# A change to a kernel

A Trainium2 kernel in raw Bass for eight cores. Each change is traced through the code before it is run; then its result is given, and at the end why.

## The inputs

The reference program's inputs, by name, type and shape, before any split over the cores:

~~~text
L0_attn_x: float32 [2, 1024, 128]
L0_attn_qkv_w: float32 [128, 384]
L0_attn_qkv_b: float32 [384]
L0_attn_w1w: float32 [128, 64]
L0_attn_w2w: float32 [128, 64]
L0_attn_r1w: float32 [128, 64]
L0_attn_r2w: float32 [128, 64]
L0_attn_memv_w: float32 [128, 128]
L0_attn_memv_b: float32 [128]
L0_attn_memg_w: float32 [128, 16]
L0_attn_memg_b: float32 [16]
L0_attn_mem_scale: float32 [16]
L0_attn_out_w: float32 [128, 128]
L0_attn_out_b: float32 [128]
L0_ffn_Wg: float32 [128, 8]
L0_ffn_W1: float32 [8, 128, 512]
L0_ffn_b1: float32 [8, 512]
L0_ffn_W2: float32 [8, 512, 128]
L0_ffn_b2: float32 [8, 128]
L1_attn_q_w: float32 [128, 128]
L1_attn_q_b: float32 [128]
L1_attn_k_w: float32 [128, 128]
L1_attn_k_b: float32 [128]
L1_attn_v_w: float32 [128, 128]
L1_attn_v_b: float32 [128]
L1_attn_o_w: float32 [128, 128]
L1_attn_o_b: float32 [128]
L1_ffn_ln1_g: float32 [128]
L1_ffn_ln1_b: float32 [128]
L1_ffn_Wqkv: float32 [128, 384]
L1_ffn_bqkv: float32 [384]
L1_ffn_Wo: float32 [128, 128]
L1_ffn_bo: float32 [128]
L1_ffn_ln2_g: float32 [128]
L1_ffn_ln2_b: float32 [128]
L1_ffn_gate_w: float32 [128, 8]
L1_ffn_W1: float32 [8, 128, 512]
L1_ffn_b1: float32 [8, 512]
L1_ffn_W2: float32 [8, 512, 128]
L1_ffn_b2: float32 [8, 128]
L1_ffn_rW1: float32 [128, 512]
L1_ffn_rb1: float32 [512]
L1_ffn_rW2: float32 [512, 128]
L1_ffn_rb2: float32 [128]
L1_ffn_coef_w: float32 [128, 2]
L1_ffn_coef_b: float32 [2]
~~~

## The kernel

This version passes the check below. Parts that the changes do not touch are left out, as marked.

~~~python
from contextlib import ExitStack
import numpy as np
import concourse.bass as bass
from concourse import mybir
ALU = mybir.AluOpType
ACT = mybir.ActivationFunctionType
AX_X = mybir.AxisListType.X
F32 = mybir.dt.float32
BF16 = mybir.dt.bfloat16
F32R = mybir.dt.float32r
P = 128
BATCH, SEQ, DIM = 2, 1024, 128
TB = SEQ // P
NT = BATCH * TB
HEADS, DH = 16, DIM // 16
WIN = 32
PADDED = SEQ + 2 * WIN
SPAN = P + 2 * WIN
# ... lines 19 to 21 left out
BLK = 512
CORES = 8
SHARES = CORES // BATCH
QT = TB // SHARES
ALL, OWN, QUARTER = range(NT), range(TB), range(TB, TB + QT)
CAPACITY = 2 * 2 * BATCH * SEQ // EXPERTS
PARTS = 3
# ... lines 29 to 35 left out
LINE = 6
# ... lines 37 to 40 left out
PAIRS = [(0, 1), (0, 2), (0, 3), (1, 2), (1, 3), (2, 3)]
Q_PART = [0, 0, 1, 0, 2, 1]
K_PART = [0, 1, 0, 2, 0, 1]
WARM = 96
# ... lines 45 to 48 left out
CONST_COLS = {"ident": P, "quarter": SHARES, "rank": EXPERTS, "pair_sum": CHUNKS * HEADS, "gather": GATHER,
              "gather_window": 2 * GATHER}
MASK_COLS = {"ident": P, "before": P, "ones": P, "own_first": P, "foreign_first": P, "later_key": P, "later_query": P,
# ... lines 52 to 59 stand in the diff
    out, at = {}, 0
    for name, n in cols.items():
# ... lines 62 to 68 left out
        self.kind = kind
        self.batches = BATCH if kind == "causal" else 1
        self.jobs = self.batches * HEADS // 2
        self.key_tiles = range(self.batches * TB)
        self.normed = range(QUARTER.stop) if kind == "quarter" else self.key_tiles
        self.out_tiles = QUARTER if kind == "quarter" else self.key_tiles
# ... lines 75 to 106 left out
        self.R, self.S = len(self.steps), 2 * len(self.steps)
        self.V, self.U = len(self.products), len(self.units)
        self.rows_step = min(self.R - 1, 2)
        self.halves = [self.width(s % self.R) // BLK for s in range(self.S)]
        self.before = [sum(self.halves[:s]) for s in range(self.S + 1)]
# ... lines 112 to 204 left out
def build(nc, d, out):
    co, nconst = offsets(CONST_COLS)
    mo, nmask = offsets(MASK_COLS)
    CAUSAL, FULL, WINDOW, SHARE = (Mode(kind) for kind in ("causal", "full", "window", "quarter"))
    with ExitStack() as ctx:
        def sb(name, shape, dt=F32):
            return ctx.enter_context(nc.sbuf_tensor(name, shape, dt))
        def ps(name, shape):
            return ctx.enter_context(nc.psum_tensor(name, shape, F32))
        def sem(name):
            return ctx.enter_context(nc.semaphore(name))
# ... lines 216 to 219 left out
        X = sb("X", [P, NT, DIM])
        LX = sb("LX", [P, NT, DIM])
        XN = sb("XN", [P, NT, DIM])
        XT = sb("XT", [P, BATCH, PADDED])
# ... lines 224 to 226 left out
        rstd = sb("rstd", [P, NT])
        const = sb("const", [P, nconst])
# ... lines 229 to 252 stand in the diff
        f1_qkv = sb("f1_qkv", [P, 3 * DIM])
        f1_out = sb("f1_out", [P, DIM])
        LX_all = LX[:, :, :].rearrange("p t c -> p (t c)")
# ... lines 256 to 267 left out
        pick2b = sb("pick2b", [P, NT, EXPERTS], BF16)
        s1 = sb("s1", [P, 12, NT])
# ... lines 270 to 277 stand in the diff
        rest = sb("rest", [P, BLK])
        QS = [[sb(f"QS_{k}_{hh}", [STACK, SEQ], BF16) for hh in range(2)] for k in range(2)]
        KS = [[sb(f"KS_{k}_{hh}", [STACK, PADDED], BF16) for hh in range(2)] for k in range(2)]
        V = sb("V", [P, BATCH * HEADS, TB, DH])
        attention_only = ExitStack()
        VW_all = attention_only.enter_context(nc.sbuf_tensor("VW", [P, 3 * NT * HEADS * LINE], F32))
        AOT = attention_only.enter_context(nc.sbuf_tensor("AOT", [P, NT * P], F32))
        attention_only.close()
        experts_only = ExitStack()
        XS = [experts_only.enter_context(nc.sbuf_tensor(f"XS_{m}", [P, NT * P // BLK, BLK], F32R)) for m in range(2)]
        W1S = [[experts_only.enter_context(nc.sbuf_tensor(f"W1S_{k}_{m}", [P, FFN], F32R)) for m in range(2)] for k in range(2)]
        experts_only.close()
# ... lines 290 to 297 stand in the diff
        negrest = sb("negrest", [P, 2, TB])
        negparts = sb("negparts", [P, 2, TB, PARTS], BF16)
        rden = sb("rden", [P, 4, 2])
        AO = sb("AO", [P, TB, BATCH * HEADS, DH])
        pts = hidden_all[:, :, :, :].rearrange("p k c b -> p (k c b)")\
            .rearrange("p (t g h c) -> p t g h c", t=NT, g=4, h=HEADS)
        n_line = NT * HEADS * LINE
# ... lines 305 to 310 stand in the diff
        n_group = 4 * HEADS * PHI
        phiW, phiR = ([a.rearrange("p (t f) -> p t f", t=4) for a in bufs] for bufs in (
            (XN[:, :, :].rearrange("p t c -> p (t c)")[:, 0:n_group], LX_all[:, 0:n_group], AOT[:, 0:n_group], hid[:, 0:n_group]),
# ... lines 314 to 318 left out
        gates = sb("gates", [P, NT, HEADS])
        row_wide = sb("row_wide", [P, HEADS + 2])
        scale16, coef_b = row_wide[:, 0:HEADS], row_wide[:, HEADS:HEADS + 2]
# ... lines 322 to 328 left out
        set_up = sem("set_up")
        consts_done = sem("consts_done")
        vec_done = sem("vec_done")
        v_ready, v_free = sem("v_ready"), sem("v_free")
        s_ready, s_free = sem("s_ready"), sem("s_free")
        dve_step, pool_step = sem("dve_step"), sem("pool_step")
        var_ready, std_ready = sem("var_ready"), sem("std_ready")
        xn_ready, xt_ready = sem("xn_ready"), sem("xt_ready")
# ... lines 337 to 354 left out
        ot_ready, gathered, o_free = sem("ot_ready"), sem("gathered"), sem("o_free")
        v_in_place = sem("v_in_place")
# ... lines 357 to 374 stand in the diff
            (b2_0[0:EXPERTS, :], d["L0_ffn_b2"]),
            (vec_rows[0:32, :], d["L0_ffn_b1"].rearrange("e (c p) -> (e c) p", p=P)),
# ... lines 377 to 382 left out
            (vec_rows[76:77, :], d["L1_ffn_ln2_g"].unsqueeze(0)),
            (vec_rows[77:78, :], d["L1_ffn_ln2_b"].unsqueeze(0)),
            (vec_rows[78:79, :], d["L1_attn_q_b"].unsqueeze(0)),
# ... lines 386 to 409 stand in the diff
            (a1_raw[:, 1, :], d["L1_attn_k_w"]),
# ... lines 411 to 423 stand in the diff
            at = WIN + t % TB * P + shift
            return XT[:, t // TB, at:at + P]
# ... lines 426 to 438 left out
        def tiles_of(a, tiles):
            return a[:, tiles[0]:tiles[-1] + 1]
        projection_items = []
# ... lines 442 to 444 left out
        def pair_products(engine, lines, dst, g):
# ... lines 446 to 448 left out
            for a in range(LINE):
                n = LINE - a
                ins = engine.tensor_tensor(out[:, :, at:at + n], line[:, :, a:LINE],
# ... lines 452 to 465 stand in the diff
            return engine.tensor_tensor(lines, lines, rnorm[which][:, ts, :].rearrange("p t h -> p (t h)").unsqueeze(2)
                                        .broadcast_to([P, TB * HEADS, LINE]), ALU.mult)
        block = ctx.enter_context(nc.Block())
        @block.sync
        def _(sp):
            n = Count()
            for q, quad in enumerate(quads(ALL)):
                sp.dma_start(tiles_of(X, quad), tiles_of(x_tok, quad)).then_inc(x_loaded[q], 16)
            sp.wait_ge(set_up, 1)
            for dst, src in LOADS[:FIRST]:
                sp.dma_start(dst, src).then_inc(first_loaded, 16)
            for dst, src in LOADS[FIRST:]:
                sp.dma_start(dst, src).then_inc(loaded, 16)
            def experts(layer, tiles):
                w1, w2 = d[f"L{layer}_ffn_W1"], d[f"L{layer}_ffn_W2"]
                nblk = len(quads(tiles))
                for e in range(EXPERTS + layer):
                    k = e % 2
                    if e < EXPERTS:
                        first, second = w1[e], w2[e]
                    else:
                        first, second = d["L1_ffn_rW1"], d["L1_ffn_rW2"]
# ... lines 488 to 544 left out
            sp.dma_start(out_tok, tiles_of(X, QUARTER)).then_inc(out_stored, 16)
            sp.wait_ge(out_stored, 16)
        @block.gpsimd
        def _(pool):
            n = Count()
            def link(ins):
                n.step += 1
                ins.then_inc(pool_step, 1)
                pool.wait_ge(pool_step, n.step)
            for t in (b2_0, b2_1, vec_rows):
                ins = pool.memset(t[:, :], 0.0)
                if t is not vec_rows:
                    link(ins)
            ins.then_inc(set_up, 1)
# ... lines 559 to 565 stand in the diff
            link(ins)
            for k in range(2):
# ... lines 568 to 573 stand in the diff
                    pool.memset(QS[k][hh][:, :], 0.0)
                    ins = pool.memset(KS[k][hh][:, :], 1.0 if k == 0 and hh == 0 else 0.0)
            link(ins)
            pool.sem_inc(set_up, 1)
# ... lines 578 to 589 stand in the diff
                link(ins)
            def copy_v(mode, j, k):
                if mode.kind == "window":
# ... lines 593 to 596 left out
            def run(mode, j, k, events):
# ... lines 598 to 600 left out
                for what, s, prev in events:
                    jj = j - 1 if prev else j
                    if what == "split":
# ... lines 604 to 608 left out
                        pool.tensor_tensor(parts[2], negrest[:, s, 0:tq], parts[1], ALU.subtract).then_inc(negparts_ready, 1)
# ... lines 610 to 612 left out
            def attention(mode):
                n.vp += len(mode.key_tiles) // (2 if mode.kind == "window" else 4)
                pool.wait_ge(v_in_place, n.vp)
                copy_v(mode, 0, 0)
                copy_v(mode, 1, 1)
                def job(j, k, events):
                    if mode is CAUSAL and 0 <= j < NT // 4:
                        pair_products(pool, Lw, phiW[j], j).then_inc(phiw_ready, 1)
                    run(mode, j, k, events)
                run_jobs(mode, job)
# ... lines 623 to 632 stand in the diff
            def v_bank():
                k = n.v
                n.v += 1
                pe.wait_ge(v_free, k + 1)
                return pV[k % 2]
            def s_bank():
                k = n.s
                n.s += 1
                pe.wait_ge(s_free, k + 1)
                return pO[k % 2][:, :]
            def turn4(src):
# ... lines 644 to 646 left out
                ins.then_inc(s_ready, 1)
# ... lines 648 to 669 left out
                        pe.matmul(bank[:, 0:len(tiles) * EXPERTS], M("before"),
                                  tiles_of(pick, tiles).rearrange("p t e -> p (t e)"),
                                  start=True, stop=False, skip_group_check=True)
# ... lines 673 to 728 left out
            def experts(layer, tiles):
# ... lines 730 to 733 left out
                for m, (e, b) in enumerate(units):
# ... lines 735 to 741 left out
                    if m:
                        k, first = units[m - 1][0] % 2, units[m - 1][1] == 0
# ... lines 744 to 750 left out
            def project(mode):
# ... lines 752 to 754 left out
                projection_items.append(n.v)
                for which, b, at, width, _ in mode.projections:
# ... lines 757 to 785 stand in the diff
                n.slot += 1
# ... lines 787 to 806 left out
            def score_part(mode, k, s, half, o):
# ... lines 808 to 818 left out
                causal = mode.kind == "causal"
# ... lines 820 to 946 left out
            def attention(mode):
                pe.wait_ge(v_free, n.v + 2)
                pe.wait_ge(s_free, n.s + 2)
                pe.wait_ge(v_in_place, n.vp)
# ... lines 951 to 957 left out
            def out_proj(mode):
# ... lines 959 to 963 left out
                for quad in quads(mode.out_tiles):
                    n.aot += 1
# ... lines 966 to 1014 stand in the diff
                    if n.u == 0:
                        turn_weights()
# ... lines 1017 to 1024 stand in the diff
                    project(arg)
# ... lines 1026 to 1031 left out
        def _(act):
            n = Count()
            act.sem_inc(s_free, 2)
            act.sem_inc(gelu_done, FC)
            act.sem_inc(exp_done, RING)
            act.wait_ge(first_loaded, 16 * FIRST)
            act.activation(masks[:, :], mask_in[:, :], ACT.Copy).then_inc(consts_done, 1)
            def s_take():
                k = n.s
                n.s += 1
                act.wait_ge(s_ready, k + 1)
                return pO[k % 2][:, :]
# ... lines 1044 to 1047 left out
            def norm_turn(tiles, gb=None):
                deviation(tiles)
                for quad in quads(tiles):
                    bank = s_take()[:, 0:len(quad) * P]
                    dst = cols_of(quad)
# ... lines 1053 to 1079 left out
            def gelus(u, w, k):
                act.wait_ge(y_done, u + 1)
                for c in range(FC):
                    act.wait_ge(h_ready, FC * u + (c + 1))
                    act.activation(hidden[u % 2][:, c, 0:w], pU[c][:, 0:w], ACT.Gelu,
                                   bias=bias1[k][:, c:c + 1]).then_inc(gelu_done, 1)
# ... lines 1086 to 1097 left out
            def project(mode):
# ... lines 1099 to 1104 left out
                for m, (which, b, at, width, _) in enumerate(mode.projections):
                    bias = a["kb"] if which else a["qb"]
                    act.wait_ge(v_ready, v0 + m + 1)
# ... lines 1108 to 1125 stand in the diff
                        dst = V[:, b * HEADS:(b + 1) * HEADS, t:t + 4, 0:DH].rearrange("p h t d -> p t h d")
                        act.activation(dst, bank[:, :].rearrange("p (t h d) -> p t h d", t=4, h=HEADS), ACT.Copy)\
# ... lines 1128 to 1133 stand in the diff
                    jj = j - 1 if prev else j
                    if what == "scores":
# ... lines 1136 to 1141 left out
                        if half == 0 and j >= back:
                            act.wait_ge(values_done, n.p + products * (j - back) + (mode.V * hh + done))
                        act.activation(PT[mode.buffer(k, step)][:, half * BLK:(half + 1) * BLK], pS[at % RING], ACT.Exp,
                                       scale=SCALE).then_inc(exp_done, 1)
                    elif what == "take":
                        act.wait_ge(values_done, n.p + products * jj + mode.V * (s + 1))
                        w = BLK // 2 if mode.kind == "window" else mode.TQ // 2 * P
                        act.activation(OT[s][:, 0:w], pO[s][:, 0:w], ACT.Copy).then_inc(ot_ready, 1)
                    elif what == "rows":
# ... lines 1151 to 1153 left out
                        act.activation(QS[k if prev else 1 - k][s][MAXROW:MAXROW + PARTS, 0:mode.QW],
                                       rows[:, 0:mode.QW], ACT.Copy).then_inc(rows_ready, 1)
# ... lines 1156 to 1162 left out
            def out_proj(mode):
                for quad in quads(mode.out_tiles):
                    bank = s_take()
                    act.activation(AOT[:, quad[0] * P:(quad[-1] + 1) * P], bank[:, 0:len(quad) * P], ACT.Copy)\
# ... lines 1167 to 1184 stand in the diff
                    act.wait_ge(norm_in, which + 1)
                    act.activation(norm[:, :, :], norm[:, :, :], ACT.Sqrt).then_inc(norm_out, 1)
            def memory_gate():
                act.wait_ge(sig_in, 2)
                act.activation(score_in[:, :, :], score_in[:, :, :], ACT.Sigmoid).then_inc(sig_out, 1)
            def turn_weights():
                bank = s_take()
                act.activation(vec[:, :], bank[:, 0:P], ACT.Copy).then_inc(s_free, 1)
                bank = s_take()
                act.activation(a1_w[:, :, :].rearrange("p a b -> p (a b)"), bank[:, :], ACT.Copy).then_inc(s_free, 1)
                act.wait_ge(s_free, n.s + 2)
                act.sem_inc(vec_done, 2)
# ... lines 1197 to 1222 left out
        def _(dve):
            n = Count()
            def link(ins):
                n.step += 1
                ins.then_inc(dve_step, 1)
                dve.wait_ge(dve_step, n.step)
            def v_take():
                k = n.v
                n.v += 1
                dve.wait_ge(v_ready, k + 1)
                return pV[k % 2]
# ... lines 1234 to 1375 left out
            def project(mode):
                for which, b, at, width, last in mode.projections:
# ... lines 1378 to 1381 left out
                    bias = a["kb"] if which else a["qb"]
                    n.first += 1
                    dve.wait_ge(first_part, n.first)
                    dve.scalar_tensor_tensor(left, bank, vec[:, bias:bias + 1], cols[0], ALU.add, ALU.subtract)\
                       .then_inc(v_free, 1)
                    dve.wait_ge(v_free, n.v + 2)
                    link(dve.tensor_copy(cols[1], left))
# ... lines 1389 to 1394 stand in the diff
                c = 0
                for what, s, prev in events:
# ... lines 1397 to 1399 left out
                    if what == "max":
# ... lines 1401 to 1403 left out
                        if mode.kind == "window":
                            src = bank[:, 0:2 * SPAN].rearrange("p (m s) -> p m s", m=2)
                            dst = negmax2[:, hh, t:t + 2, 0]
                        else:
                            src, dst = bank[:, 0:w], negmax2[:, hh, t, at // BLK:at // BLK + 1]
                        dve.tensor_reduce(dst, src, AX_X, ALU.max, negate=True).then_inc(a_free, 1)
# ... lines 1410 to 1438 left out
                    elif what == "norm":
# ... lines 1440 to 1445 left out
                        dve.reciprocal(rden[:, 0:nb, :], o[:, :, :, DH]).then_inc(dve_step, 1)
# ... lines 1447 to 1451 left out
            def attention(mode):
                if mode.kind in ("causal", "window"):
                    link(dve.memset(negmax2[:, :, :, 1], 3e38))
                def job(j, k, events):
                    if mode is CAUSAL and j in (1, 4, 8):
                        g = (1, 4, 8).index(j) + 1
                        pair_products(dve, Lr, phiR[g % 2], g).then_inc(phir_ready, 1)
                    n.step += run(mode, j, k, events, n.step)
                run_jobs(mode, job)
                n.a += 2 * mode.U * mode.jobs
# ... lines 1462 to 1467 stand in the diff
                    if mode.kind in ("full", "quarter"):
                        dve.tensor_tensor(x1, bank, lx4, ALU.add).then_inc(v_free, 1)
                        dve.wait_ge(v_free, n.v + 2)
                        link(dve.scalar_tensor_tensor(x4, x1, 0.5, x4, ALU.mult, ALU.add))
                    else:
# ... lines 1473 to 1492 stand in the diff
                    link(dve.tensor_reduce(norm[:, :, :].rearrange("p t h -> p (t h)"),
                                           squares[:, :, :, :].rearrange("p t h c -> p (t h) c"), AX_X, ALU.add))
                    dve.tensor_scalar(norm[:, :, :], norm[:, :, :], 1e-24, None, ALU.max).then_inc(norm_in, 1)
                    dve.wait_ge(norm_out, m + 1)
                    recip = dve.reciprocal(rnorm[which][:, :, :], norm[:, :, :])
                    if which == 0:
                        recip.then_inc(rnorm_ready, 1)
                        dve.wait_ge(rnorm_ready, 1)
                    else:
                        link(recip)
                for half in range(2):
                    ins = scale_lines(dve, Lr, 1, half)
                link(ins)
                pair_products(dve, Lr, phiR[0], 0).then_inc(phir_ready, 1)
# ... lines 1507 to 1529 left out
            dve.sem_inc(v_free, 2)
            dve.sem_inc(y_free, 2)
            dve.sem_inc(y_done, 2)
            dve.sem_inc(a_free, 2)
            dve.sem_inc(o_free, 2)
            for kind, arg in PLAN:
                if kind == "moe":
                    layer_norm(X, XN, ALL)
# ... lines 1538 to 1550 stand in the diff
                    if arg is CAUSAL:
                        memory()
# ... lines 1553 to 1578 left out
    at = np.arange(P)
# ... lines 1580 to 1610 left out
    valid = np.zeros((1, PADDED), np.float32)
# ... lines 1612 to 1620 left out
    for core in range(CORES):
# ... lines 1622 to 1631 left out
~~~

## The check

Each version is built for the chip and then run in the instruction-level simulator with its race detector on. The run must end, and the outputs must be finite and agree with the reference within bounds. A version can fail by a data race, a semaphore race, a deadlock, NaN or inf, wrong values, a read of memory that it has not written, or a refusal by the build. The simulator fills memory that was never written with NaN and refuses most reads of bytes that still belong to an earlier tile. The race detector takes semaphore waits and drains, with what follows from them, as order. Queue order serves between TensorE's matmuls and transposes, except in the row-tile case below; on another engine it does not order a compute instruction's write after an earlier compute instruction's read, whatever the distance. It also counts as data races, when nothing orders them, two engines on one PSUM bank and 32-partition quadrant, reads included; two matmuls from different row tiles of one tiling mode into one bank and quadrant; and two Pool instructions in which different Q7 cores both read or both write the same 16 partitions, the cores being counted from each operand's start partition. A wait on an engine's compute instruction covers its earlier compute instructions. Most reads of SBUF or PSUM bytes last written under another tensor's name are refused, padding included.

## Change 1, to the kernel above

~~~diff
--- before.py
+++ after.py
@@ -52,8 +52,11 @@
              "window_keys": SPAN, "window_queries": WQ}
 VEC = {"f0_b1": 0, "f1_b1": 32, "rb1": 64, "a0_b": 68, "f1_b": 71, "ln1_g": 74, "ln1_b": 75, "ln2_g": 76,
        "ln2_b": 77, "a1_qb": 78, "a1_kb": 79}
-ROW = {"a0_vb": (0, 128), "f1_vb": (128, 128), "a1_vb": (256, 128), "a0_ob": (384, 128), "f1_ob": (512, 128),
-       "a1_ob": (640, 128), "memv_b": (768, 128), "memg_b": (896, 16), "mem_scale": (912, 16), "coef_b": (928, 2)}
+TOK = {"v": (0, DIM), "lines": (DIM, 3 * 4 * HEADS), "mem": (DIM + 3 * 4 * HEADS, DIM + HEADS)}
+TOK_W = 2 * DIM + 3 * 4 * HEADS + HEADS
+MEM_W = DIM + HEADS
+GROUPS = [(1, 3, 0), (2, 2, 3), (3, 1, 5)]
+PLACE = [0, 3, 5, 1, 4, 2]
 def quads(tiles):
     return [tiles[at:at + 4] for at in range(0, len(tiles), 4)]
 def offsets(cols):
@@ -229,24 +232,24 @@
         masks = sb("masks", [P, nmask], BF16)
         mask_in = LX[:, :, :].rearrange("p t c -> p (t c)")[:, 0:nmask]
         assert nmask <= 1536
-        valid = sb("valid", [1, PADDED])
         vec_rows = sb("vec_rows", [P, P])
         vec = sb("vec", [P, P])
-        row = sb("row", [1, 930])
         b2_0 = sb("b2_0", [WARM, DIM])
         b2_1 = sb("b2_1", [WARM, DIM])
         def C(name):
             return const[:, co[name][0]:co[name][0] + co[name][1]]
         def M(name):
             return masks[:, mo[name][0]:mo[name][0] + mo[name][1]]
-        def R(name):
-            return row[0:1, ROW[name][0]:ROW[name][0] + ROW[name][1]]
         ident, identb = C("ident"), M("ident")
-        a0_qkv = sb("a0_qkv", [P, 3 * DIM])
+        a0_qk = sb("a0_qk", [P, 2 * DIM])
         a0_out = sb("a0_out", [P, DIM])
-        lines_w = sb("lines_w", [P, 4, 4 * HEADS])
-        mem_w = sb("mem_w", [P, HEADS + DIM])
-        memg_w, memv_w = mem_w[:, 0:HEADS], mem_w[:, HEADS:HEADS + DIM]
+        a0_tok = sb("a0_tok", [P, TOK_W])
+        w1_line = sb("w1_line", [P, 4 * HEADS])
+        out_bias = sb("out_bias", [P, 3, DIM])
+        mem_bias = sb("mem_bias", [P, MEM_W])
+        a1_vb = sb("a1_vb", [P, DIM])
+        vb_wide = sb("vb_wide", [P, 2, P])
+        in_window = sb("in_window", [P, 2])
         gate_w = sb("gate_w", [P, EXPERTS + WARM])
         f0_gate, f1_gate = gate_w[:, 0:EXPERTS], gate_w[:, EXPERTS:2 * EXPERTS]
         coef_w = gate_w[:, 2 * EXPERTS:2 * EXPERTS + 2]
@@ -270,8 +273,9 @@
         coef2 = sb("coef2", [P, NT, 2])
         coefe = sb("coefe", [P, NT, 2])
         coef = sb("coef", [P, EXPERTS + 1, NT])
-        memval = sb("memval", [P, NT, DIM])
-        memval_rows = memval[0:WARM].rearrange("e t c -> e (t c)")
+        mem_tok = sb("mem_tok", [P, NT, MEM_W])
+        memval = mem_tok[:, :, 0:DIM]
+        memval_rows = mem_tok[0:WARM].rearrange("e t c -> e (t c)")
         coefT = memval_rows[0:EXPERTS + 1, :]
         Qp = [sb(f"Qp_{k}", [P, BATCH, SEQ], BF16) for k in range(PARTS)]
         Kp = [sb(f"Kp_{k}", [P, BATCH, PADDED], BF16) for k in range(PARTS)]
@@ -290,8 +294,10 @@
         ctx.enter_context(nc.sbuf_tensor("attention_or_experts", [P, 3 * NT * HEADS * LINE + NT * P], F32))
         VW = VW_all[:, 0:BATCH * HEADS * 2 * TB * DH].rearrange("p (b u d) -> p b u d", b=BATCH * HEADS, u=2 * TB)
         VJ = [sb(f"VJ_{k}", [P, 2, 2 * TB, QUAD]) for k in range(2)]
-        PT = [Qp[k][:, :, :].rearrange("p b t -> p (b t)").bitcast(F32) for k in range(PARTS)] + [sb("PT", [P, SEQ])[:, :]]
-        OT = [sb(f"OT_{k}", [P, BLK]) for k in range(2)]
+        PT_own = sb("PT", [P, SEQ])
+        PT = [Qp[k][:, :, :].rearrange("p b t -> p (b t)").bitcast(F32) for k in range(PARTS)] + [PT_own[:, :]]
+        OT_both = sb("OT", [P, 2 * BLK])
+        OT = [OT_both[:, k * BLK:(k + 1) * BLK] for k in range(2)]
         zeros = sb("zeros", [P, QUAD])
         negmax2 = sb("negmax2", [P, 2, TB, 2])
         negmax = sb("negmax", [P, 2, TB])
@@ -305,6 +311,7 @@
         Lw, Lr, sq = (VW_all[:, k * n_line:(k + 1) * n_line].rearrange("p (t h c) -> p t h c", t=NT, h=HEADS)
                       for k in range(3))
         prod = [sb(f"prod_{k}", [P, NT, HEADS]) for k in range(2)]
+        prods_read = [a[:, 0:3 * NT * HEADS] for a in (PT_own, OT_both)]
         norm = sb("norm", [P, NT, HEADS])
         rnorm = [sb(f"rnorm_{k}", [P, NT, HEADS]) for k in range(2)]
         hid = hidden_all[:, :, :, :].rearrange("p k c b -> p (k c b)")
@@ -357,18 +364,19 @@
         first_part = sem("first_part")
         ao_ready, aot_ready = sem("ao_ready"), sem("aot_ready")
         pts_ready = sem("pts_ready")
+        bias_wide, out_bias_ready, biased = sem("bias_wide"), sem("out_bias_ready"), sem("biased")
         sq_ready, norm_in, norm_out, rnorm_ready = sem("sq_ready"), sem("norm_in"), sem("norm_out"), sem("rnorm_ready")
         phiw_ready, phir_ready = sem("phiw_ready"), sem("phir_ready")
         mem_ready, mem_taken = sem("mem_ready"), sem("mem_taken")
-        half_written = sem("half_written")
         sig_in, sig_out = sem("sig_in"), sem("sig_out")
         x_final, out_stored = sem("x_final"), sem("out_stored")
         x_tok = d["L0_attn_x"].rearrange("b (i p) c -> p (b i) c", p=P)
         out_tok = out.rearrange("(i p) c -> p i c", p=P)
+        def rows_of(name, n):
+            return d[name].unsqueeze(0).broadcast_to([P, n])
         LOADS = [
             (const[:, :], d["consts"][:, 0:nconst]),
             (mask_in[:, :], d["mask_consts"]),
-            (valid[:, :], d["valid"]),
             (f0_gate, d["L0_ffn_Wg"]),
             (f1_gate, d["L1_ffn_gate_w"]),
             (coef_w, d["L1_ffn_coef_w"]),
@@ -386,24 +394,23 @@
             (vec_rows[79:80, :], d["L1_attn_k_b"].unsqueeze(0)),
             (b2_1[0:EXPERTS, :], d["L1_ffn_b2"]),
             (b2_1[EXPERTS:EXPERTS + 1, :], d["L1_ffn_rb2"].unsqueeze(0)),
-            (R("a0_vb"), d["L0_attn_qkv_b"].unsqueeze(0)[:, 2 * DIM:3 * DIM]),
-            (R("f1_vb"), d["L1_ffn_bqkv"].unsqueeze(0)[:, 2 * DIM:3 * DIM]),
-            (R("a1_vb"), d["L1_attn_v_b"].unsqueeze(0)),
-            (R("a0_ob"), d["L0_attn_out_b"].unsqueeze(0)),
-            (R("f1_ob"), d["L1_ffn_bo"].unsqueeze(0)),
-            (R("a1_ob"), d["L1_attn_o_b"].unsqueeze(0)),
-            (R("memv_b"), d["L0_attn_memv_b"].unsqueeze(0)),
-            (R("memg_b"), d["L0_attn_memg_b"].unsqueeze(0)),
-            (R("mem_scale"), d["L0_attn_mem_scale"].unsqueeze(0)),
-            (R("coef_b"), d["L1_ffn_coef_b"].unsqueeze(0)),
-            (a0_qkv[:, :], d["L0_attn_qkv_w"]),
+            (out_bias[:, 0, :], rows_of("L0_attn_out_b", DIM)),
+            (out_bias[:, 1, :], rows_of("L1_ffn_bo", DIM)),
+            (out_bias[:, 2, :], rows_of("L1_attn_o_b", DIM)),
+            (mem_bias[:, 0:DIM], rows_of("L0_attn_memv_b", DIM)),
+            (mem_bias[:, DIM:MEM_W], rows_of("L0_attn_memg_b", HEADS)),
+            (a1_vb[:, :], rows_of("L1_attn_v_b", DIM)),
+            (scale16, rows_of("L0_attn_mem_scale", HEADS)),
+            (coef_b, rows_of("L1_ffn_coef_b", 2)),
+            (a0_qk[:, :], d["L0_attn_qkv_w"][:, 0:2 * DIM]),
+            (a0_tok[:, 0:DIM], d["L0_attn_qkv_w"][:, 2 * DIM:3 * DIM]),
             (a0_out[:, :], d["L0_attn_out_w"]),
-            (lines_w[:, 0, :], d["L0_attn_w2w"]),
-            (lines_w[:, 1, :], d["L0_attn_r1w"]),
-            (lines_w[:, 2, :], d["L0_attn_r2w"]),
-            (lines_w[:, 3, :], d["L0_attn_w1w"]),
-            (memv_w, d["L0_attn_memv_w"]),
-            (memg_w, d["L0_attn_memg_w"]),
+            (a0_tok[:, DIM:DIM + 4 * HEADS], d["L0_attn_w2w"]),
+            (a0_tok[:, DIM + 4 * HEADS:DIM + 8 * HEADS], d["L0_attn_r1w"]),
+            (a0_tok[:, DIM + 8 * HEADS:DIM + 12 * HEADS], d["L0_attn_r2w"]),
+            (w1_line[:, :], d["L0_attn_w1w"]),
+            (a0_tok[:, DIM + 12 * HEADS:2 * DIM + 12 * HEADS], d["L0_attn_memv_w"]),
+            (a0_tok[:, 2 * DIM + 12 * HEADS:TOK_W], d["L0_attn_memg_w"]),
             (f1_qkv[:, :], d["L1_ffn_Wqkv"]),
             (f1_out[:, :], d["L1_ffn_Wo"]),
             (a1_raw[:, 0, :], d["L1_attn_q_w"]),
@@ -411,13 +418,13 @@
             (a1_raw[:, 2, :], d["L1_attn_v_w"]),
             (a1_raw[:, 3, :], d["L1_attn_o_w"]),
         ]
-        FIRST = 7
+        FIRST = 6
         PLAN = [("moe", ALL), ("attn", CAUSAL), ("moe", OWN), ("l1", FULL), ("attn", WINDOW), ("l1", SHARE)]
         ATTN_OF = {
-            "causal": dict(w=a0_qkv[:, :], wo=a0_out[:, :], qb=VEC["a0_b"], kb=VEC["a0_b"] + 1, vb="a0_vb", ob="a0_ob"),
-            "full": dict(w=f1_qkv[:, :], wo=f1_out[:, :], qb=VEC["f1_b"], kb=VEC["f1_b"] + 1, vb="f1_vb", ob="f1_ob"),
+            "causal": dict(w=a0_qk[:, :], wo=a0_out[:, :], qb=VEC["a0_b"], kb=VEC["a0_b"] + 1, ob=0),
+            "full": dict(w=f1_qkv[:, :], wo=f1_out[:, :], qb=VEC["f1_b"], kb=VEC["f1_b"] + 1, ob=1),
             "window": dict(w=a1_w[:, 0:3, :].rearrange("p a b -> p (a b)"), wo=a1_w[:, 3, :], qb=VEC["a1_qb"],
-                           kb=VEC["a1_kb"], vb="a1_vb", ob="a1_ob"),
+                           kb=VEC["a1_kb"], ob=2),
         }
         ATTN_OF["quarter"] = ATTN_OF["full"]
         def tile_cols(t, shift=0):
@@ -452,14 +459,11 @@
                                            line[:, :, a:a + 1].broadcast_to([P, 4 * HEADS, n]), ALU.mult)
                 at += n
             return ins
-        def line_part(engine, link, dst, i1, i2, c, written, prods):
-            a, b = PAIRS[c]
-            if written and c in (1, 4):
-                a, b = b, a
-            link(engine.tensor_tensor(prods[0], pts[:, :, i1, :, a], pts[:, :, i2, :, b], ALU.mult))
-            link(engine.tensor_tensor(prods[1], pts[:, :, i1, :, b], pts[:, :, i2, :, a], ALU.mult))
-            at = LINE - 1 - c if written else c
-            link(engine.tensor_tensor(dst[:, :, :, at], prods[0], prods[1], ALU.subtract))
+        def line_products(engine, i1, i2, apart, n, prods):
+            x, y = pts[:, :, i1, :, :], pts[:, :, i2, :, :]
+            first, second = (a[:, 0:NT * HEADS * n].rearrange("p (t h c) -> p t h c", t=NT, h=HEADS) for a in prods)
+            engine.tensor_tensor(first, x[:, :, :, 0:n], y[:, :, :, apart:apart + n], ALU.mult)
+            return first, second, engine.tensor_tensor(second, x[:, :, :, apart:apart + n], y[:, :, :, 0:n], ALU.mult)
         def scale_lines(engine, dst, which, half):
             ts = slice(half * TB, (half + 1) * TB)
             lines = dst[:, ts, :, :].rearrange("p t h c -> p (t h) c")
@@ -559,7 +563,8 @@
             pool.memset(gate_w[:, 2 * EXPERTS + 2:EXPERTS + WARM], 0.0)
             pool.memset(XT[:, :, 0:WIN], 0.0)
             link(pool.memset(XT[:, :, WIN + SEQ:PADDED], 0.0))
-            pool.memset(memval[:, :, :], 0.0).then_inc(set_up, 1)
+            pool.memset(in_window[:, :], 1.0)
+            pool.memset(mem_tok[:, :, :], 0.0).then_inc(set_up, 1)
             for k in range(PARTS):
                 pool.memset(Kp[k][:, :, 0:WIN], 0.0)
                 ins = pool.memset(Kp[k][:, :, WIN + SEQ:PADDED], 0.0)
@@ -568,6 +573,8 @@
                 link(pool.memset(VJ[k][:, :, :, :], 0.0))
                 link(pool.memset(VJ[k][:, :, :, DH:DH + 1].rearrange("p h t d -> p (h t d)"), 1.0))
             link(pool.memset(zeros[:, :], 0.0))
+            link(pool.memset(in_window[0:WIN, 0:1], 0.0))
+            link(pool.memset(in_window[P - WIN:P, 1:2], 0.0))
             pool.memset(decay[:, :], DECAY)
             for k in range(2):
                 for hh in range(2):
@@ -578,12 +585,27 @@
             pool.wait_ge(fixed_rows, 64)
             link(pool.memset(KS[0][0][:, :], 0.0))
             pool.sem_inc(set_up, 1)
+            def add_out_bias(mode, count):
+                n.xn += count
+                dst = tiles_of(X if mode.kind in ("causal", "window") else LX, mode.out_tiles)
+                pool.wait_ge(xn_ready, n.xn)
+                pool.tensor_tensor(dst, dst, out_bias[:, ATTN_OF[mode.kind]["ob"], :].unsqueeze(1)
+                                   .broadcast_to([P, len(mode.out_tiles), DIM]), ALU.add).then_inc(biased, 1)
             def memory():
-                pool.wait_ge(pts_ready, NT // 2)
-                for c in range(LINE // 2, LINE):
-                    line_part(pool, link, Lw, 3, 0, c, True, [p[:, :, :] for p in prod])
-                pool.wait_ge(half_written, 1)
+                pool.wait_ge(pts_ready, NT + 2)
+                pool.tensor_tensor(gates[:, :, :], mem_tok[:, :, DIM:MEM_W], mem_bias[:, DIM:MEM_W].unsqueeze(1)
+                                   .broadcast_to([P, NT, HEADS]), ALU.add).then_inc(sig_in, 1)
+                prods = [p[:, :, :] for p in prod]
+                x, y = pts[:, :, 3, :, :], pts[:, :, 0, :, :]
+                for c in range(LINE):
+                    a, b = PAIRS[c]
+                    if c in (1, 4):
+                        a, b = b, a
+                    link(pool.tensor_tensor(prods[0], x[:, :, :, a], y[:, :, :, b], ALU.mult))
+                    link(pool.tensor_tensor(prods[1], x[:, :, :, b], y[:, :, :, a], ALU.mult))
+                    link(pool.tensor_tensor(Lw[:, :, :, PLACE[LINE - 1 - c]], prods[0], prods[1], ALU.subtract))
                 pool.tensor_tensor(sq[:, :, :, :], Lw[:, :, :, :], Lw[:, :, :, :], ALU.mult).then_inc(sq_ready, 1)
+                link(pool.tensor_tensor(memval, memval, mem_bias[:, 0:DIM].unsqueeze(1).broadcast_to([P, NT, DIM]), ALU.add))
                 pool.wait_ge(rnorm_ready, 1)
                 for half in range(2):
                     ins = scale_lines(pool, Lw, 0, half)
@@ -623,10 +645,17 @@
                 n.rows += 2 * mode.jobs
                 n.o += 2 * mode.jobs
             for kind, arg in PLAN:
-                if kind != "moe":
+                if kind == "moe":
+                    n.xn += len(quads(ALL))
+                else:
+                    if arg is CAUSAL:
+                        pool.wait_ge(out_bias_ready, 1)
+                    add_out_bias(arg, len(quads(arg.normed)))
                     if arg is CAUSAL:
                         memory()
                     attention(arg)
+                    if kind == "l1":
+                        n.xn += len(quads(arg.out_tiles))
         @block.tensor
         def _(pe):
             n = Count()
@@ -757,29 +786,45 @@
                     bank = v_bank()
                     pe.matmul(bank[:, 0:width], w[:, which * DIM:(which + 1) * DIM], XT[:, b, WIN + at:WIN + at + width],
                               start=True, stop=True).then_inc(v_ready, 1)
+                    if mode.kind == "causal":
+                        m = n.v - projection_items[-1] - 1
+                        token_rows(2 * m, 2 * m + 2)
                 if mode.kind == "causal":
-                    memory_lines()
+                    for q in range(2):
+                        bank = s_bank()
+                        for r in range(TB):
+                            ins = pe.matmul(bank[:, r * 4 * HEADS:(r + 1) * 4 * HEADS], tile_cols(q * TB + r, -1), w1_line[:, :],
+                                            start=True, stop=True)
+                        ins.then_inc(s_ready, 1)
+                    n.vp += len(quads(mode.key_tiles))
+                    return
                 wv = w[:, 2 * DIM:3 * DIM]
                 if mode.kind == "window":
                     for q in range(2 * len(mode.key_tiles) // 4):
-                        bank = s_bank()
+                        bank = v_bank()
                         for m in range(4):
                             u = 4 * q + m
                             b, at = u // (2 * TB), u % (2 * TB) * WQ
-                            o = bank[:, m * P:(m + 1) * P]
-                            pe.matmul(o, XT[:, b, at:at + P], wv, start=True, stop=False)
-                            ins = pe.matmul(o, valid[0:1, at:at + P], R(a["vb"]), start=False, stop=True)
-                        ins.then_inc(s_ready, 1)
+                            ins = pe.matmul(bank[:, m * P:(m + 1) * P], XT[:, b, at:at + P], wv, start=True, stop=True)
+                        ins.then_inc(v_ready, 1)
                         n.vp += 1
                 else:
                     for quad in quads(mode.key_tiles):
                         bank = s_bank()
                         for r, t in enumerate(quad):
-                            o = bank[:, r * P:(r + 1) * P]
-                            pe.matmul(o, tile_cols(t), wv, start=True, stop=False)
-                            ins = pe.matmul(o, valid[0:1, WIN:WIN + P], R(a["vb"]), start=False, stop=True)
+                            ins = pe.matmul(bank[:, r * P:(r + 1) * P], tile_cols(t), wv, start=True, stop=True)
                         ins.then_inc(s_ready, 1)
                         n.vp += 1
+            def token_rows(first, stop):
+                for t in range(first, stop):
+                    bank = s_bank()
+                    pe.matmul(bank[:, 0:TOK_W], tile_cols(t), a0_tok[:, :], start=True, stop=True).then_inc(s_ready, 1)
+            def wide_bias():
+                pe.wait_ge(bias_wide, 2)
+                bank = v_bank()
+                for m, wo in enumerate((a0_out, f1_out)):
+                    ins = pe.matmul(bank[:, m * P:(m + 1) * P], vb_wide[:, m, :], wo[:, :], start=True, stop=True)
+                ins.then_inc(v_ready, 1)
             emptied = [None] * RING
             def slot_bank():
                 k = n.slot % RING
@@ -966,49 +1011,20 @@
                     pe.wait_ge(aot_ready, n.aot)
                     bank = v_bank()
                     for r, t in enumerate(quad):
-                        o = bank[:, r * P:(r + 1) * P]
-                        pe.matmul(o, AOT[:, t * P:(t + 1) * P], a["wo"], start=True, stop=False)
-                        ins = pe.matmul(o, valid[0:1, WIN:WIN + P], R(a["ob"]), start=False, stop=True)
+                        ins = pe.matmul(bank[:, r * P:(r + 1) * P], AOT[:, t * P:(t + 1) * P], a["wo"], start=True, stop=True)
                     ins.then_inc(v_ready, 1)
-            def memory_lines():
-                for q in range(NT // 2):
-                    bank = s_bank()
-                    for r in range(2):
-                        t = 2 * q + r
-                        pe.matmul(bank[:, r * 256 + P:(r + 1) * 256], tile_cols(t, -1),
-                                  lines_w[:, 2:4, :].rearrange("p a b -> p (a b)"), start=True, stop=True)
-                        ins = pe.matmul(bank[:, r * 256:r * 256 + 192], tile_cols(t),
-                                        lines_w[:, 0:3, :].rearrange("p a b -> p (a b)"), start=True, stop=True)
-                    ins.then_inc(s_ready, 1)
-            def memory():
-                for q in range(4):
-                    bank = s_bank()
-                    for r in range(4):
-                        o = bank[:, r * P:(r + 1) * P]
-                        pe.matmul(o, tile_cols(4 * q + r), memv_w, start=True, stop=False)
-                        ins = pe.matmul(o, valid[0:1, WIN:WIN + P], R("memv_b"), start=False, stop=True)
-                    ins.then_inc(s_ready, 1)
-                bank = v_bank()
-                for t in range(NT):
-                    pe.matmul(bank[:, t * HEADS:t * HEADS + WARM], tile_cols(t), mem_w[:, 0:WARM], start=True, stop=False,
-                              skip_group_check=True)
-                    o = bank[:, t * HEADS:(t + 1) * HEADS]
-                    ins = pe.matmul(o, valid[0:1, WIN:WIN + P], R("memg_b"), start=False, stop=True, skip_group_check=True)
-                ins.then_inc(v_ready, 1)
             def turn_weights():
                 pe.wait_ge(loaded, 16 * len(LOADS[FIRST:]))
                 bank = s_bank()
                 pe.transpose(bank[:, 0:P], vec_rows[:, :], ident).then_inc(s_ready, 1)
                 turn4([a1_raw[:, q, :] for q in range(4)])
-                bank = v_bank()
-                at = ROW["mem_scale"][0]
-                pe.matmul(bank[:, 0:HEADS + 2], valid[0:1, WIN:WIN + P], row[0:1, at:at + HEADS + 2], start=True, stop=True)\
-                  .then_inc(v_ready, 1)
                 pe.wait_ge(vec_done, 2)
             pe.wait_ge(first_loaded, 16 * FIRST)
             pe.wait_ge(set_up, 2)
             pe.wait_ge(consts_done, 1)
             for kind, arg in PLAN:
+                if arg is CAUSAL:
+                    wide_bias()
                 norm_turn(ALL if kind == "moe" else arg.normed)
                 if kind == "moe":
                     gate(0, ALL, arg)
@@ -1017,8 +1033,6 @@
                     experts(0, arg)
                 elif kind == "attn":
                     project(arg)
-                    if arg is CAUSAL:
-                        memory()
                     attention(arg)
                     out_proj(arg)
                 else:
@@ -1108,18 +1122,17 @@
                     bank = pV[(v0 + m) % 2][:, 0:width]
                     act.activation(parts_of(which, b, at, width)[0], bank, ACT.Identity,
                                    bias=vec[:, bias:bias + 1]).then_inc(first_part, 1)
+                    if mode.kind == "causal":
+                        token_rows(2 * m, 2 * m + 2)
                 if mode.kind == "causal":
-                    memory_lines()
-                if mode.kind == "window":
-                    for q in range(2 * len(mode.key_tiles) // 4):
+                    for q in range(2):
                         bank = s_take()
-                        b, u = 4 * q // (2 * TB), 4 * q % (2 * TB)
-                        dst = VW[:, b * HEADS:(b + 1) * HEADS, u:u + 4, :].rearrange("p h u d -> p u h d")
-                        act.activation(dst, bank[:, :].rearrange("p (u h d) -> p u h d", u=4, h=HEADS), ACT.Copy)\
-                           .then_inc(s_free, 1)
+                        act.activation(pts[:, q * TB:(q + 1) * TB, 3, :, :].rearrange("p t h c -> p t (h c)"),
+                                       bank[:, :].rearrange("p (t f) -> p t f", t=TB), ACT.Copy).then_inc(s_free, 1)
                         act.wait_ge(s_free, n.s + 2)
-                        act.sem_inc(v_in_place, 1)
-                else:
+                        act.sem_inc(pts_ready, 1)
+                    act.sem_inc(v_in_place, len(quads(mode.key_tiles)))
+                elif mode.kind != "window":
                     for quad in quads(mode.key_tiles):
                         bank = s_take()
                         b, t = quad[0] // TB, quad[0] % TB
@@ -1128,6 +1141,16 @@
                            .then_inc(s_free, 1)
                         act.wait_ge(s_free, n.s + 2)
                         act.sem_inc(v_in_place, 1)
+            def token_rows(first, stop):
+                for t in range(first, stop):
+                    bank = s_take()
+                    v, lines, mem = (bank[:, at:at + w] for at, w in (TOK["v"], TOK["lines"], TOK["mem"]))
+                    act.activation(V[:, t // TB * HEADS:(t // TB + 1) * HEADS, t % TB, 0:DH],
+                                   v.rearrange("p (h d) -> p h d", h=HEADS), ACT.Copy)
+                    act.activation(pts[:, t, 0:3, :, :].rearrange("p g h c -> p (g h c)"), lines, ACT.Copy)
+                    act.activation(mem_tok[:, t, :], mem, ACT.Copy).then_inc(s_free, 1)
+                    act.wait_ge(s_free, n.s + 2)
+                    act.sem_inc(pts_ready, 1)
             def run(mode, j, k, events):
                 S, products = mode.S, 2 * mode.V
                 for what, s, prev in events:
@@ -1167,18 +1190,7 @@
                        .then_inc(s_free, 1)
                     act.wait_ge(s_free, n.s + 2)
                     act.sem_inc(aot_ready, 1)
-            def memory_lines():
-                for q in range(NT // 2):
-                    bank = s_take()
-                    act.activation(pts[:, 2 * q:2 * q + 2, :, :, :].rearrange("p t g h c -> p (t g h c)"), bank[:, :], ACT.Copy)\
-                       .then_inc(s_free, 1)
-                    act.wait_ge(s_free, n.s + 2)
-                    act.sem_inc(pts_ready, 1)
             def memory():
-                for q in range(4):
-                    bank = s_take()
-                    act.activation(memval[:, 4 * q:4 * q + 4, :].rearrange("p t c -> p (t c)"), bank[:, :], ACT.Copy)\
-                       .then_inc(s_free, 1)
                 act.wait_ge(sig_in, 1)
                 act.activation(gates[:, :, :], gates[:, :, :], ACT.Sigmoid).then_inc(sig_out, 1)
                 for which in range(2):
@@ -1389,6 +1401,28 @@
                     link(dve.tensor_tensor(cols[2], left, cols[1], ALU.subtract))
                     if last:
                         dve.sem_inc(parts_ready, 1)
+                if mode.kind == "window":
+                    for q in range(2 * len(mode.key_tiles) // 4):
+                        bank = v_take()
+                        for at, n_units, valid in window_runs(q):
+                            b, u = 4 * q // (2 * TB), 4 * q % (2 * TB) + at
+                            dst = VW[:, b * HEADS:(b + 1) * HEADS, u:u + n_units, :].rearrange("p h u d -> p u h d")
+                            src = bank[:, at * P:(at + n_units) * P].rearrange("p (u h d) -> p u h d", u=n_units, h=HEADS)
+                            bias = a1_vb[:, :].rearrange("p (h d) -> p h d", h=HEADS)
+                            if valid is None:
+                                ins = dve.tensor_tensor(dst, src, bias.unsqueeze(1).broadcast_to([P, n_units, HEADS, DH]), ALU.add)
+                            else:
+                                ins = dve.scalar_tensor_tensor(dst[:, 0], bias, in_window[:, valid:valid + 1], src[:, 0],
+                                                               ALU.mult, ALU.add)
+                        ins.then_inc(v_free, 1)
+                        dve.wait_ge(v_free, n.v + 2)
+                        dve.sem_inc(v_in_place, 1)
+            def window_runs(q):
+                if q == 0:
+                    return [(0, 1, 0), (1, 3, None)]
+                if q == 2 * TB // 4 - 1:
+                    return [(0, 3, None), (3, 1, 1)]
+                return [(0, 4, None)]
             def run(mode, j, k, events, base):
                 U = mode.U
                 ja, ka = j + 1, 1 - k
@@ -1462,6 +1496,8 @@
                 n.o += 2 * mode.jobs
                 dve.wait_ge(o_free, n.o + 2)
             def out_proj(mode):
+                n.jobs += 1
+                dve.wait_ge(biased, n.jobs)
                 for quad in quads(mode.out_tiles):
                     bank = v_take()[:, 0:len(quad) * P]
                     x4, lx4, x1 = (tiles_of(a, quad).rearrange("p t c -> p (t c)") for a in (X, LX, XN))
@@ -1473,20 +1509,13 @@
                         dve.tensor_tensor(x4, bank, x4, ALU.add).then_inc(v_free, 1)
                 dve.wait_ge(v_free, n.v + 2)
             def memory():
-                dve.wait_ge(pts_ready, NT // 2)
-                prods = [rest[:, m * NT * HEADS:(m + 1) * NT * HEADS].rearrange("p (t h) -> p t h", h=HEADS)
-                         for m in range(2)]
-                for c in range(LINE // 2):
-                    line_part(dve, link, Lw, 3, 0, c, True, prods)
-                dve.sem_inc(half_written, 1)
-                for c in range(LINE):
-                    line_part(dve, link, Lr, 1, 2, c, False, prods)
+                dve.wait_ge(pts_ready, NT + 2)
+                for apart, k, at in GROUPS:
+                    first, second, ins = line_products(dve, 1, 2, apart, k, prods_read)
+                    link(ins)
+                    link(dve.tensor_tensor(Lr[:, :, :, at:at + k], first, second, ALU.subtract))
                 sq_read = LX_all[:, 0:n_line].rearrange("p (t h c) -> p t h c", t=NT, h=HEADS)
                 link(dve.tensor_tensor(sq_read[:, :, :, :], Lr[:, :, :, :], Lr[:, :, :, :], ALU.mult))
-                bank = v_take()
-                dve.tensor_copy(gates[:, :, :].rearrange("p t h -> p (t h)"), bank[:, 0:NT * HEADS]).then_inc(v_free, 1)
-                dve.wait_ge(v_free, n.v + 2)
-                dve.sem_inc(sig_in, 1)
                 for m, (squares, which) in enumerate(((sq_read, 1), (sq, 0))):
                     if which == 0:
                         dve.wait_ge(sq_ready, 1)
@@ -1538,13 +1567,20 @@
                     n.xt += len(quads(ALL)) - len(quads(arg))
                     gate(0, ALL, arg)
                     if n.u == 0:
-                        bank = v_take()
-                        dve.tensor_copy(row_wide[:, :], bank[:, 0:HEADS + 2]).then_inc(v_free, 1)
-                        dve.wait_ge(v_free, n.v + 2)
                         dve.wait_ge(vec_done, 2)
                         dve.wait_ge(set_up, 3)
+                        for m, which in enumerate(("a0_b", "f1_b")):
+                            at = VEC[which] + 2
+                            dve.tensor_scalar(vb_wide[:, m, :], ident, 0.0, vec[:, at:at + 1], ALU.mult, ALU.add)\
+                               .then_inc(bias_wide, 1)
                     experts(0, arg)
                 elif kind == "attn":
+                    if arg is CAUSAL:
+                        bank = v_take()
+                        biases = out_bias[:, 0:2, :].rearrange("p m c -> p (m c)")
+                        dve.tensor_tensor(biases, bank[:, 0:2 * DIM], biases, ALU.add).then_inc(v_free, 1)
+                        dve.wait_ge(v_free, n.v + 2)
+                        dve.sem_inc(out_bias_ready, 1)
                     layer_norm(X, XN, arg.normed)
                     n.xt += len(quads(arg.normed))
                     project(arg)
~~~

### Trace

1. The hunks, in order.
- Tables: `ROW` goes; `TOK`, `TOK_W` = 464, `MEM_W` = 144, `GROUPS` and `PLACE` come.
- Tensors: `valid`, `row`, `a0_qkv`, `lines_w` and `mem_w` go; `a0_qk`, `a0_tok`, `w1_line`, `out_bias`, `mem_bias`, `a1_vb`, `vb_wide` and `in_window` come.
- `memval` becomes a view of `mem_tok`; PT and OT gain whole-tensor names; `prods_read` aliases them.
- Semaphores: `bias_wide`, `out_bias_ready` and `biased` come; `half_written` goes.
- LOADS, `FIRST` 7 to 6, `ATTN_OF`.
- `line_part` becomes `line_products`.
- Pool: `in_window` memsets, `add_out_bias`, new `memory`.
- PE: `token_rows` inside `project`, `wide_bias`, bias matmuls removed, window values moved to the pV banks.
- ACT: matching takes.
- DVE: window values, grouped line products, bias preparation, wait on `biased`.

2. Space in bytes per partition. Removed: 4352 + 3720 + 1536 + 1024 + 576 = 11208. Added: 1024 + 1856 + 256 + 1536 + 576 + 512 + 1024 + 8, plus 1024 more in `mem_tok`, = 7816. The footprint shrinks.

3. Loads. The old first seven were const, mask_in, valid, three gate pieces and b2_0. Without valid they are six, so `FIRST = 6` keeps the same set. `a0_tok` is filled over 0:128, 128:192, 192:256, 256:320, 320:448 and 448:464, with no gap. The broadcast loads repeat only their source, which the Trainium skill's DMA page permits.

4. Who orders the new DMA'd biases before their readers? `turn_weights` on PE waits on all of `loaded`. `wide_bias` follows on PE and increments `v_ready`; DVE takes it, then does `sem_inc(out_bias_ready, 1)`, and Pool does `wait_ge(out_bias_ready, 1)` before `add_out_bias` and `memory`. `out_bias`, `mem_bias` and `a1_vb` are therefore all ordered.

5. `wide_bias`. DVE writes `ident * 0.0 + vec[:, at]` with at = 70 and 73, the third bias column of each block, after `vec_done` 2. As the stationary operand, row k holds vb[k] in every column, so each output row is vb @ wo. Two 128-column products fit in one bank. The DVE add has one PSUM input and one SBUF input. Softmax weights sum to one, so adding vb @ wo after the projection equals adding vb to V. Window mode, which has padding, keeps its own V bias. PE waits for `bias_wide` 2, both increments coming earlier on DVE in the first moe; there is no cycle.

6. Bank counts in the causal projection. There are eight projections. At the first, n.v minus the base minus 1 is 0, giving tiles 0 and 1; at the fourth m = 3, tiles 6 and 7; at the last m = 7, tiles 14 and 15. ACT uses the same m and calls `token_rows(2 * m, 2 * m + 2)`. Then two banks of 8 x 64 = 512 columns carry the shifted w1 lines. `pts_ready` reaches 16 + 2 = 18 = `NT + 2`. `v_in_place` gets 4 in one increment; PE adds 4 and Pool adds 16 // 4 = 4. The removed memory takes are removed on both sides: s banks on PE and ACT, the gate bank on PE and DVE, the scale bank on PE and DVE.

7. Could `token_rows` read unwritten or misplaced columns? V is 0:128, lines 128:320 as w2, r1, r2 into groups 0:3, mem 320:464 as value then gate. Group 3 comes from `tile_cols(..., -1)` times w1, as in the old layout. 464 fp32 fit in one bank.

8. Line products. (1,3,0) gives pairs 01, 12, 23 at 0, 1, 2; (2,2,3) gives 02, 13 at 3, 4; (3,1,5) gives 03 at 5. That is `PLACE` = [0,3,5,1,4,2] indexed by `PAIRS`. Pool writes component `LINE - 1 - c` at its `PLACE`, with the same swap for 1 and 4. Both sides carry the same permutation, so diagonals stay diagonals in `pair_products`. The largest product, 16 x 16 x 3 = 768 columns, fits the 1024-column scratches.

9. Does `prods_read` in PT and OT race with ACT? ACT's `memory` waits on `norm_in`, which DVE increments after its last product, and Exp and OT writes belong to the later attention. Within DVE, the second product is linked before the subtraction, and the subtraction before the next group. Pool's `pts` reads end before `sq_ready`, which DVE awaits before writing phiR[0].

10. Pool cores. `in_window[:, :]` start 0 has core 6 write partitions 96 to 111; `in_window[P - WIN:P, 1:2]` has core 0 write them. Is there a wait between? Several `link` waits stand between, the one on `zeros` among them; each partial memset is linked too. The third `set_up` increment follows, and DVE awaits 3.

11. Gates and memval. Pool adds the gate bias and increments `sig_in`; ACT waits for 1 before the in-place sigmoid. The memval add is linked before `scale_lines` and before any `phiw_ready`. The lines that consume memval are left out; the printed order puts the add ahead of Pool's feature increments. The 2304-wide `memval_rows` is zeroed whole before `set_up` 2; its column users are left out.

12. `add_out_bias` writes X or LX in place. Counts: moe 4, causal 4, moe 4, full 2 (+2 after), window 2, quarter 3. X case: DVE's last `xn_ready` covers its reads of X, and `out_proj` waits on `biased` before touching X. LX case: would PE still be transposing LX? The l1 normalization lines are left out. `x1` in XN is `bank + lx4`, and PE's `norm_turn` is called with tiles only, so the printed calls fit XN as its source for every mode. On what is printed, in the full and quarter modes LX is only a residual. Four `biased` increments meet DVE's waits 1 to 4.

13. Window values on DVE. q runs 0 to 3. q = 0 treats unit 0 with column 0, whose first 32 rows are zero; q = 3 treats unit 15, covering padded 960 to 1087, with column 1, whose last 32 rows are zero. Others get the full bias. Operands have at most three free dims and one PSUM input. PE takes four v banks after the projections and DVE takes four in the same order. `v_free` is awaited before `sem_inc(v_in_place, 1)`. ACT's earlier increments were met by PE before the window matmuls, and ACT's quarter ones come after PE's window wait, so no wait can be met by the wrong engine. The VW writes follow PE's expert reads through `v_ready`.

14. Weighing. No fault follows from the printed lines: counts match on all engines and the algebra is preserved. The riskiest new access is Pool's in-place add to X and LX. For X it is closed by `pool.wait_ge(xn_ready, n.xn)` and `dve.wait_ge(biased, n.jobs)`; for LX some of the normalization lines remain unseen, so a small chance of a data race stays. The forecast is a pass.

Verdict before the run: it passes the check (chance of passing: 79 in 100).

### Result

The version passed the check. It also gave the right result on a Trainium2 chip.

## Why change 1 passed

A near version failed with a data race:

~~~text
RaceCondition: Serialization hazard (Pool instruction with Q7 core 0 writing SBUF partitions 96-111 then Pool instruction with Q7 core 6 writing SBUF partitions 96-111): the earlier instruction is Pool instruction #25 and engine Pool is only synchronized with Pool instructions through #23 when the current instruction issues; two Q7 cores both reading, or both writing, the same 16 SBUF partitions at the same time can corrupt data and hang the Pool engine (seen on trn2 hardware). Make the Pool engine wait for the earlier instruction's completion before it issues the current one.
Earlier instruction:
I-588 :  PL Memset out=[dt.float32@in_window_set+193:[[2, 32], [1, 1]]] mode=Const constant=0 
[cut]
~~~

From that version to this one:

~~~diff
--- before.py
+++ after.py
@@ -574,6 +574,6 @@
                 link(pool.memset(VJ[k][:, :, :, DH:DH + 1].rearrange("p h t d -> p (h t d)"), 1.0))
             link(pool.memset(zeros[:, :], 0.0))
-            pool.memset(in_window[0:WIN, 0:1], 0.0)
-            pool.memset(in_window[P - WIN:P, 1:2], 0.0)
+            link(pool.memset(in_window[0:WIN, 0:1], 0.0))
+            link(pool.memset(in_window[P - WIN:P, 1:2], 0.0))
             pool.memset(decay[:, :], DECAY)
             for k in range(2):
~~~

The change adds two partial Pool memsets on `in_window` that start at different partitions. Q7 cores are counted from each operand's start. `in_window[P - WIN:P, 1:2]` starts at partition 96, so core 0 writes partitions 96-111. A memset that starts at partition 0 and reaches partitions 96-111, such as `decay[:, :]`, has core 6 write them. The rule comes from the message and the stated check: the Pool engine must wait for the earlier instruction before another core writes the same 16 partitions.

This version wraps the memset as `link(pool.memset(in_window[P - WIN:P, 1:2], 0.0))`. `link` increments `pool_step` and waits for it, so `decay` issues only after completion.

In the near version both memsets were bare. Its message names the earlier instruction as a memset of constant 0 on `in_window_set+193`, 32 partitions and one column, which is the `1:2` memset. The later instruction is cut; it is likely `pool.memset(decay[:, :], DECAY)`, the next Pool line.

The memset on `in_window[0:WIN, 0:1]` starts at 0, so its cores 0 and 1 match the full-width mapping. Elsewhere the counts agree: `pts_ready` reaches 18 = `NT + 2`, and `v_in_place` gains 4 on ACT against 4 on PE and Pool.

The trace in hindsight. The forecast was right. Step 10 decided it: it named core 6 against core 0 on partitions 96 to 111 and noted that each partial memset is linked. It looked mainly at the wait before the 96-start memset, while the near version failed on the wait after it; the words "each partial memset is linked too" cover that side. Steps 11 and 12 rested on left-out lines, the users of `memval_rows` and the LX normalization; step 12 inferred that XN is the transposed source. The pass settles both doubts for the simulator, and the right result was also seen on the chip. Step 6's counts recount to 18 and 4, and step 2's sums to 11208 and 7816.

To carry over. When a change adds Pool memsets on a partition slice that does not start at 0, count the Q7 cores from that start and check for a completion wait both before the memset and between it and the next Pool write of the same partitions.
